# A change to a kernel

A Trainium2 kernel in Tile. Each change is traced through the code before it is run; then its result is given, and at the end why.

## The inputs

From the reference program:

~~~python
kernel_name = 'mk_xattn_ffn_d4_seqx_r8_09b288'
~~~

The reference program's inputs, by name, type and shape:

~~~text
x: float32 [4, 256, 256]
ctx_1024: float32 [4, 512, 128]
mask_BxS2_bf1: bool [4, 512]
L0_xattn_Wq: float32 [256, 256]
L0_xattn_bq: float32 [256]
L0_xattn_Wk: float32 [128, 256]
L0_xattn_bk: float32 [256]
L0_xattn_Wv: float32 [128, 256]
L0_xattn_bv: float32 [256]
L0_xattn_Wkv_dca: float32 [128, 512]
L0_xattn_bkv_dca: float32 [512]
L0_xattn_qn_w: float32 [16]
L0_xattn_qn_b: float32 [16]
L0_xattn_kn_w: float32 [16]
L0_xattn_kn_b: float32 [16]
L0_xattn_kn_dca_w: float32 [16]
L0_xattn_kn_dca_b: float32 [16]
L0_xattn_Wo: float32 [256, 256]
L0_xattn_bo: float32 [256]
L0_ffn_w_gate: float32 [256, 1024]
L0_ffn_w_up: float32 [256, 1024]
L0_ffn_w_down: float32 [1024, 256]
L1_xattn_Wq: float32 [256, 2048]
L1_xattn_Wk: float32 [128, 2048]
L1_xattn_Wv: float32 [128, 2048]
L1_xattn_Wo: float32 [2048, 256]
L1_xattn_gq: float32 [128]
L1_xattn_gk: float32 [128]
L1_ffn_in_gamma: float32 [256]
L1_ffn_in_beta: float32 [256]
L1_ffn_agg_w: float32 [256, 256]
L1_ffn_agg_b: float32 [256]
L1_ffn_pn_gamma: float32 [256]
L1_ffn_pn_beta: float32 [256]
L1_ffn_d1_w: float32 [256, 1024]
L1_ffn_d1_b: float32 [1024]
L1_ffn_d2_w: float32 [1024, 256]
L1_ffn_d2_b: float32 [256]
L1_ffn_bc_w: float32 [256, 256]
L1_ffn_bc_b: float32 [256]
L1_ffn_gate_w: float32 [256, 256]
L1_ffn_gate_b: float32 [256]
L1_ffn_out_gamma: float32 [256]
L1_ffn_out_beta: float32 [256]
L2_xattn_Wq: float32 [256, 2048]
L2_xattn_Wk: float32 [128, 1024]
L2_xattn_Wv: float32 [128, 1024]
L2_xattn_Wo: float32 [2048, 256]
L2_ffn_gate_w: float32 [64, 256]
L2_ffn_experts_w1: float32 [64, 176, 256]
L2_ffn_experts_w2: float32 [64, 256, 176]
L2_ffn_shared_gate_up: float32 [704, 256]
L2_ffn_shared_down: float32 [256, 352]
L3_xattn_Wq: float32 [256, 2048]
L3_xattn_Wk: float32 [128, 1024]
L3_xattn_Wv: float32 [128, 1024]
L3_xattn_Wo: float32 [2048, 256]
L3_ffn_gate_w: float32 [256, 32]
L3_ffn_w_gate: float32 [32, 256, 96]
L3_ffn_w_up: float32 [32, 256, 96]
L3_ffn_w_down: float32 [32, 96, 256]
~~~

## The kernel

This version passes the check below. Parts that the changes do not touch are left out, as marked.

~~~python
import math
from contextlib import ExitStack
import concourse.bass as bass
import concourse.tile as tile
from concourse import mybir
from concourse.masks import make_identity, make_upper_triangular
from concourse._compat import with_exitstack
F32 = mybir.dt.float32
U8 = mybir.dt.uint8
AF = mybir.ActivationFunctionType
ALU = mybir.AluOpType
AX = mybir.AxisListType
PSUM = bass.MemoryType.PSUM
DRAM = bass.MemoryType.DRAM
P = 128
B, S, D = 4, 256, 256
T = B * S
NT = T // P
NK = D // P
S2, DC = 512, 128
NKT = S2 // P
H = 16
CH = 512
NCH = T // CH
NEG = -1.0e30
LAYERS = ("a0", "f0", "a1", "f1", "a2", "f2", "a3", "f3")
def row(v, n):
    return v.unsqueeze(0).to_broadcast([n, v.shape[0]])
class Model:
    def __init__(self, ctx: ExitStack, tc: tile.TileContext, aps, out):
        self.tc, self.nc, self.aps, self.out = tc, tc.nc, aps, out
        nc = self.nc
        pool = lambda name, bufs, **kw: ctx.enter_context(tc.tile_pool(name=name, bufs=bufs, **kw))
        self.const = pool("const", 1)
        self.weights = pool("weights", 3)
        self.stats = pool("stats", 4)
        self.acts = pool("acts", 4)
        self.psum = pool("psum", 4, space=PSUM)
        self.dram = pool("dram", 1, space=DRAM)
        self.n_copies = 0
        self.ident = self.const.tile([P, P], F32, name="ident")
        make_identity(nc, self.ident)
        self.half = self.const.tile([P, H], F32, name="half")
        nc.gpsimd.memset(self.half, -0.5)
        self.x = []
        for i in range(NT):
            x = self.const.tile([P, D], F32, name=f"x{i}")
            nc.sync.dma_start(x, aps["x"][i * P : (i + 1) * P, :])
            self.x.append(x)
        self.ctxT = self.const.tile([P, B, S2], F32, name="ctxT")
        nc.sync.dma_start(self.ctxT, aps["ctxT"].rearrange("d (b s) -> d b s", b=B))
        self.ctx = self.const.tile([P, B, NKT, DC], F32, name="ctx")
        for b in range(B):
            self.transposed(self.ctx[:, b], [self.ctxT[:, b, kt * P : (kt + 1) * P] for kt in range(NKT)], f"ctx_{b}")
    def work(self, name):
        return self.psum.tile([P, 512], F32, tag="work", name=name)
    def held(self, name):
        return self.psum.tile([P, 512], F32, tag="held", name=name)
    def w8(self, shape, name):
        return self.weights.tile(shape, F32, tag="w8", name=name)
    def load(self, t, src):
        self.nc.sync.dma_start(t, src)
        return t
    def copy(self, out, in_):
        self.n_copies += 1
        if self.n_copies % 2:
            self.nc.scalar.copy(out, in_)
        else:
            self.nc.vector.tensor_copy(out, in_)
    def matmuls(self, out, pairs):
        last = len(pairs) - 1
        for n, (lhsT, rhs) in enumerate(pairs):
            self.nc.tensor.matmul(out, lhsT, rhs, start=n == 0, stop=n == last)
    def rsqrt(self, out, var, scale, eps, name):
        n = var.shape[-1]
        p = var.shape[0]
        t = self.stats.tile([P, H], F32, tag="rs", name=f"rs_{name}")
        self.nc.vector.tensor_scalar(t[:p, :n], var, scale, eps, ALU.mult, ALU.add)
        self.nc.gpsimd.tensor_tensor(out, t[:p, :n], self.half[:p, :n], ALU.pow)
    def normalize(self, out, x, eps, name):
        nc, p = self.nc, x.shape[0]
        st = self.stats.tile([P, 6], F32, tag="bn", name=f"bn_{name}")
        mv = self.stats.tile([P, 2], F32, tag="mv", name=f"mv_{name}")
        r = self.stats.tile([P, 1], F32, tag="rstd", name=f"rstd_{name}")
        nc.vector.bn_stats(st[:p], x)
        nc.vector.bn_aggr(mv[:p], st[:p])
        self.rsqrt(r[:p], mv[:p, 1:2], 1.0, eps, name)
        nc.vector.tensor_scalar(out, x, mv[:p, 0:1], r[:p], ALU.subtract, ALU.mult)
    def transposed(self, out, blocks, name):
        ps = self.held(f"tp_{name}")
        w = blocks[0].shape[0]
        for n, block in enumerate(blocks):
            self.nc.tensor.transpose(ps[:, n * w : (n + 1) * w], block, self.ident[:w, :w])
        self.copy(out, ps[:, : len(blocks) * w].rearrange("p (n w) -> p n w", w=w))
    def normed(self, tag, keep=None):
        xnT = []
        for c in range(NCH):
            xT = self.acts.tile([P, NK, CH], F32, tag="xnT", name=f"xnT_{tag}_{c}", bufs=2)
            for i in range(CH // P):
                n = c * (CH // P) + i
                if keep is None:
                    xn = self.acts.tile([P, D], F32, tag="xn", name=f"xn_{tag}_{n}", bufs=3)
                else:
                    xn = keep.tile([P, D], F32, tag="xn_kept", name=f"xn_{tag}_{n}", bufs=NT)
                    self.kept.append(xn)
                self.normalize(xn, self.x[n], 1e-5, f"{tag}_{n}")
                self.transposed(
                    xT[:, :, i * P : (i + 1) * P],
                    [xn[:, k * P : (k + 1) * P] for k in range(NK)],
                    f"{tag}_{n}",
                )
            xnT.append(xT)
        return xnT
    def tokens(self, xnT, k, at, n):
        c, at = divmod(at, CH)
        return xnT[c][:, k, at : at + n]
    def add_to_x(self, i, ps):
        self.nc.vector.tensor_tensor(self.x[i], self.x[i], ps, ALU.add)
    def a0(self):
        nc, aps, tc = self.nc, self.aps, self.tc
        HD, DCA = 16, 16
        MAIN = S2 - DCA
        G = 4
        NG = H // G
        SCALE = HD**-0.5
        EPS = 1e-6
        with tc.tile_pool(name="a0c", bufs=1) as cp, tc.tile_pool(name="a0", bufs=2) as p:
            wq = self.load(cp.tile([P, NK, D], F32, name="a0wq"), aps["L0_xattn_Wq"].rearrange("(k p) n -> p k n", p=P))
            wkv = cp.tile([P, 2, D], F32, name="a0wkv")
            nc.sync.dma_start(wkv[:, 0, :], aps["L0_xattn_Wk"])
            nc.sync.dma_start(wkv[:, 1, :], aps["L0_xattn_Wv"])
            wdca = cp.tile([P, H, 2, HD], F32, name="a0wdca")
# ... lines 133 to 135 left out
            wo = cp.tile([P, NG, D], F32, name="a0wo")
            nc.gpsimd.memset(wo, 0.0)
            wo_src = aps["L0_xattn_Wo"].rearrange("(g j d) n -> j d g n", g=NG, j=G)
            for j in range(G):
                nc.sync.dma_start(wo[32 * j : 32 * j + HD], wo_src[j])
            bq = self.load(cp.tile([P, D], F32, name="bq"), row(aps["L0_xattn_bq"], P))
            bo = self.load(cp.tile([P, D], F32, name="bo"), row(aps["L0_xattn_bo"], P))
            bkv = cp.tile([P, 2, D], F32, name="bkv")
# ... lines 144 to 146 left out
            bkv3 = cp.tile([P, H, 2, HD], F32, name="bkv3")
# ... lines 148 to 156 left out
            affine = cp.tile([P, 6], F32, name="affine")
# ... lines 158 to 161 left out
            q_affine = cp.tile([P, 2], F32, name="q_affine")
            nc.vector.tensor_scalar_mul(q_affine, affine[:, 0:2], SCALE)
            ctx3 = cp.tile([P, 2, B, P], F32, name="ctx3")
# ... lines 165 to 167 left out
            def head_norm(out, t, name):
                mean = p.tile([P, H], F32, tag="hmean", name=f"hm_{name}")
                nc.vector.tensor_reduce(mean, t, AX.X, ALU.add)
                nc.vector.tensor_scalar_mul(mean, mean, 1.0 / HD)
                cen = p.tile([P, H, HD], F32, tag="hcen", name=f"hc_{name}")
                nc.vector.tensor_tensor(cen, t, mean.unsqueeze(2).to_broadcast([P, H, HD]), ALU.subtract)
                sq = p.tile([P, H, HD], F32, tag="hsq", name=f"hs_{name}")
                nc.scalar.activation(sq, cen, AF.Square)
                var = p.tile([P, H], F32, tag="hvar", name=f"hv_{name}")
                nc.vector.tensor_reduce(var, sq, AX.X, ALU.add)
                r = p.tile([P, H], F32, tag="hr", name=f"hr_{name}")
                self.rsqrt(r, var, 1.0 / HD, EPS, name)
                nc.vector.tensor_tensor(out, cen, r.unsqueeze(2).to_broadcast([P, H, HD]), ALU.mult)
            def to_heads(pad, name):
                ps = self.held(f"th_{name}")
                flat = pad.rearrange("p h d -> p (h d)")
                for g in range(NG):
                    nc.tensor.transpose(ps[:, g * P : (g + 1) * P], flat[:, g * P : (g + 1) * P], self.ident)
                return ps.rearrange("p (g t) -> p g t", t=P)
            pads = []
            for n in range(3):
                pad = cp.tile([P, H, 2 * HD], F32, name=f"pad{n}")
# ... lines 190 to 193 left out
            for n in range(2):
                v = cp.tile([P, NKT, H, 2 * HD], F32, name=f"vpad{n}")
# ... lines 196 to 198 left out
            def prepare(b):
                nonlocal n_pads
                qT = p.tile([P, NG, S], F32, tag="qT", name=f"qT_{b}")
                for i in range(S // P):
# ... lines 203 to 205 left out
                    t = p.tile([P, D], F32, tag="q", name=f"q_{name}")
# ... lines 207 to 214 left out
                kT = p.tile([P, NG, S2], F32, tag="kT", name=f"kT_{b}")
                v = vs[b % 2]
                for kt in range(NKT):
# ... lines 218 to 226 left out
                    kv = p.tile([P, H, 2, HD], F32, tag="kv", name=f"kv_{name}")
# ... lines 228 to 245 left out
            def scores(b, h, i, qT, kT):
                g, r = h // G, slice(32 * (h % G), 32 * (h % G) + HD)
                name = f"a0_{b}_{h}_{i}"
                ps = self.work(f"sc_{name}")
                self.matmuls(ps, [(qT[r, g, i * P : (i + 1) * P], kT[r, g, :])])
                return self.softmax(p, ps, name, [(0, MAIN), (MAIN, S2)])
            prepared = prepare(0)
            for b in range(B):
                qT, kT, v = prepared
                cT = p.tile([P, NG, S], F32, tag="cT", name=f"cT_{b}", bufs=1)
                units = [(h, i) for h in range(H) for i in range(S // P)]
                weights, pending = {}, []
                def finish(h, i, pr):
                    if i == 0:
                        weights[h] = p.tile([P, NKT, S], F32, tag="PT", name=f"PT_{b}_{h}")
                    self.transposed(
                        weights[h][:, :, i * P : (i + 1) * P],
                        [pr[:, kt * P : (kt + 1) * P] for kt in range(NKT)], f"a0p_{b}_{h}_{i}",
                    )
                    if i == S // P - 1:
                        g, j = divmod(h, G)
                        if j == 0:
                            weights["out"] = self.held(f"pv_a0_{b}_{g}")
                        po = weights["out"]
                        self.matmuls(
                            po[32 * j : 32 * j + 32, :S], [(v[:, kt, h, :], weights[h][:, kt, :]) for kt in range(NKT)]
                        )
                        if j == G - 1:
                            self.copy(cT[:, g, :], po[:, :S])
# ... lines 275 to 288 left out
    def softmax(self, p, ps, name, parts, mask=None, valid=None):
        nc = self.nc
        pr = p.tile([P, S2], F32, tag="probs", name=f"pr_{name}", bufs=4)
        st = self.stats.tile([P, 3, len(parts)], F32, tag=f"sm{len(parts)}", name=f"sm_{name}")
# ... lines 293 to 308 left out
    def attend(self, p, tag, b, heads, share, qT, kT, v, outT, mask=None, valid=None):
        NI = S // P
        pending, weights = [], {}
        def finish(n, h, i, pr):
            m = n % share
            if m == 0 and i == 0:
                weights[0] = p.tile([P, NKT, share * S], F32, tag="PT", name=f"PT_{tag}_{b}_{h}")
            wT, at = weights[0], m * S + i * P
            self.transposed(
                wT[:, :, at : at + P], [pr[:, kt * P : (kt + 1) * P] for kt in range(NKT)], f"{tag}p_{b}_{h}_{i}"
            )
            if m == share - 1 and i == NI - 1:
                po = self.held(f"pv_{tag}_{b}_{h}")
                self.matmuls(po[:, : share * S], [(v(h, kt), wT[:, kt, :]) for kt in range(NKT)])
                self.copy(
                    outT[:, h + 1 - share : h + 1, :], po[:, : share * S].rearrange("p (h t) -> p h t", h=share)
                )
# ... lines 326 to 332 left out
        for unit in pending:
            finish(*unit)
    def project_out(self, tag, b, outT, wo):
        for i in range(S // P):
            ps = self.work(f"o_{tag}_{b}_{i}")
            self.matmuls(ps[:, :D], [(outT[:, h, i * P : (i + 1) * P], wo[:, h, :]) for h in range(H)])
            self.add_to_x(b * (S // P) + i, ps[:, :D])
    def f0(self):
        nc, aps, tc = self.nc, self.aps, self.tc
        I = 1024
        NI = I // P
        Q = I // 4
# ... lines 345 to 347 left out
        with tc.tile_pool(name="f0", bufs=2) as p:
            xnT = self.normed("f0")
            def hidden(i):
                h = p.tile([P, I], F32, tag="h", name=f"h_{i}")
                for n in range(I // 512):
# ... lines 353 to 356 left out
                    g = p.tile([P, 512], F32, tag="g", name=f"gs_{i}_{n}")
                    nc.scalar.activation(g, pg, AF.Silu)
                    nc.vector.tensor_tensor(h[:, cols], pu, g, ALU.mult)
                mag = p.tile([P, I], F32, tag="mag", name=f"mag_{i}")
# ... lines 361 to 363 left out
                for m in range(3):
                    c = p.tile([P, 3 - m, Q], F32, tag=f"c{m}", name=f"c{m}_{i}")
# ... lines 366 to 368 left out
                total = p.tile([P, 4, Q], F32, tag="total", name=f"tot_{i}")
# ... lines 370 to 384 left out
            def down(i, h):
                hT = p.tile([P, NI, P], F32, tag="hT", name=f"hT_{i}")
                for n in range(0, NI, 4):
                    self.transposed(
                        hT[:, n : n + 4, :], [h[:, m * P : (m + 1) * P] for m in range(n, n + 4)], f"f0_{i}_{n}"
                    )
                ps = self.held(f"d_{i}")
                self.matmuls(ps[:, :D], [(hT[:, n, :], wd[:, n, :]) for n in range(NI)])
                self.add_to_x(i, ps[:, :D])
            before = None
            for i in range(NT):
                h = hidden(i)
                if before is not None:
                    down(i - 1, before)
                before = h
            down(NT - 1, before)
    def a1(self):
        nc, aps, tc = self.nc, self.aps, self.tc
        HD = 128
        HG = 4
        EPS = 1e-5
        wk, wv = self.w8([P, H * HD], "a1wk"), self.w8([P, H * HD], "a1wv")
        self.load(wk, aps["L1_xattn_Wk"])
        self.load(wv, aps["L1_xattn_Wv"])
        with tc.tile_pool(name="a1c", bufs=1) as cp, tc.tile_pool(name="a1", bufs=2) as p:
            wq = cp.tile([P, NK, H * HD], F32, name="a1wq")
            self.load(wq, aps["L1_xattn_Wq"].rearrange("(k p) n -> p k n", p=P))
            wo = self.load(cp.tile([P, H, D], F32, name="a1wo"), aps["L1_xattn_Wo"].rearrange("(h p) n -> p h n", p=P))
            g = cp.tile([P, 2], F32, name="gqk")
            nc.sync.dma_start(g[:, 0:1], aps["L1_xattn_gq"].unsqueeze(1))
            nc.sync.dma_start(g[:, 1:2], aps["L1_xattn_gk"].unsqueeze(1))
            nc.vector.tensor_scalar_mul(g[:, 0:1], g[:, 0:1], 1.0 / math.sqrt(HD))
            xnT = self.normed("a1")
            def head_rms(ps, outT, gain, name):
                sq = p.tile([P, HG * HD], F32, tag="sq", name=f"sq_{name}")
                nc.scalar.activation(sq, ps, AF.Square)
                ss = self.stats.tile([P, HG], F32, tag="ss", name=f"ss_{name}")
                nc.vector.tensor_reduce(ss, sq.rearrange("p (h d) -> p h d", h=HG), AX.X, ALU.add)
                r = self.stats.tile([P, HG], F32, tag="rr", name=f"rr_{name}")
                self.rsqrt(r, ss, 1.0 / HD, EPS, name)
                n = p.tile([P, HG, HD], F32, tag="nrm", name=f"nrm_{name}")
                nc.vector.tensor_tensor(
                    n, ps.rearrange("p (h d) -> p h d", h=HG), r.unsqueeze(2).to_broadcast([P, HG, HD]), ALU.mult
                )
                pt = self.held(f"t_{name}")
                for h in range(HG):
                    nc.tensor.transpose(pt[:, h * P : (h + 1) * P], n[:, h, :], self.ident)
                nc.scalar.mul(outT, pt.rearrange("p (h t) -> p h t", h=HG), gain)
            def prepare(b, hg):
                cols = slice(hg * HG * HD, (hg + 1) * HG * HD)
                qT = p.tile([P, HG, S], F32, tag="qT", name=f"qT1_{b}_{hg}")
                kT = p.tile([P, HG, S2], F32, tag="kT", name=f"kT1_{b}_{hg}")
                v = p.tile([P, NKT, HG * HD], F32, tag="v", name=f"v1_{b}_{hg}")
                for i in range(S // P):
                    name = f"a1q_{b}_{hg}_{i}"
                    ps = self.work(f"ps_{name}")
                    self.matmuls(ps, [(self.tokens(xnT, k, b * S + i * P, P), wq[:, k, cols]) for k in range(NK)])
                    head_rms(ps, qT[:, :, i * P : (i + 1) * P], g[:, 0:1], name)
                for kt in range(NKT):
                    name = f"a1k_{b}_{hg}_{kt}"
                    at = slice(kt * P, (kt + 1) * P)
                    ps = self.work(f"ps_{name}")
                    self.matmuls(ps, [(self.ctxT[:, b, at], wk[:, cols])])
                    head_rms(ps, kT[:, :, at], g[:, 1:2], name)
                    pv = self.work(f"pv_{name}")
                    self.matmuls(pv, [(self.ctxT[:, b, at], wv[:, cols])])
                    self.copy(v[:, kt, :], pv)
                return qT, kT, v
            groups = [(b, hg) for b in range(B) for hg in range(H // HG)]
            prepared = prepare(*groups[0])
            for n, (b, hg) in enumerate(groups):
# ... lines 456 to 458 left out
                if hg == 0:
                    outT = p.tile([P, H, S], F32, tag="outT", name=f"outT1_{b}", bufs=1)
                h0 = hg * HG
                self.attend(
                    p, "a1", b, range(h0, h0 + HG), 1,
                    lambda h: qT[:, h - h0, :], lambda h: kT[:, h - h0, :],
                    lambda h, kt: v[:, kt, (h - h0) * HD : (h - h0 + 1) * HD], outT,
                )
                if hg == H // HG - 1:
                    self.project_out("a1", b, outT, wo)
    def weight_products(self, tag, layer, wqk, wvo):
        nc, aps, tc = self.nc, self.aps, self.tc
        HD, KV = 128, 8
        SHARE = H // KV
        with tc.tile_pool(name=f"{tag}st", bufs=2) as st:
            for name, half in (("k", 0), ("v", 1)):
                w = self.load(st.tile([P, KV * HD], F32, tag="w", name=f"{tag}w{name}"), aps[f"{layer}_xattn_W{name}"])
                wT = st.tile([P, KV, DC], F32, tag="wT", name=f"{tag}w{name}T")
                for n in range(0, KV, 4):
                    self.transposed(wT[:, n : n + 4, :], [w[:, m * HD : (m + 1) * HD] for m in range(n, n + 4)],
                                    f"{tag}w{name}_{n}")
                if half == 0:
                    wq_src = aps[f"{layer}_xattn_Wq"].rearrange("(k p) n -> p k n", p=P)
                    for hk in range(0, KV, 2):
                        wq = self.load(st.tile([P, NK, 2 * SHARE * HD], F32, tag="wq", name=f"{tag}wq_{hk}"),
                                       wq_src[:, :, hk * SHARE * HD : (hk + 2) * SHARE * HD])
                        wqT = st.tile([P, NK, 2 * SHARE, P], F32, tag="wqT", name=f"{tag}wqT_{hk}")
                        for k in range(NK):
                            self.transposed(wqT[:, k], [wq[:, k, m * HD : (m + 1) * HD] for m in range(2 * SHARE)],
                                            f"{tag}wq_{hk}_{k}")
                            ps = self.work(f"{tag}wqk_{hk}_{k}")
                            for m in range(2 * SHARE):
                                self.matmuls(ps[:, m * DC : (m + 1) * DC], [(wqT[:, k, m, :], wT[:, hk + m // SHARE, :])])
                            nc.scalar.mul(
                                wqk[:, k, hk * SHARE : (hk + 2) * SHARE, :],
                                ps.rearrange("p (h d) -> p h d", d=DC), 1.0 / math.sqrt(HD),
                            )
                else:
                    wo_src = aps[f"{layer}_xattn_Wo"].rearrange("(h p) n -> p h n", p=P)
                    for hk in range(0, KV, 2):
                        wo = self.load(st.tile([P, 2 * SHARE, D], F32, tag="wo", name=f"{tag}wo_{hk}"),
                                       wo_src[:, hk * SHARE : (hk + 2) * SHARE, :])
                        for m in range(2):
                            h0 = (hk + m) * SHARE
                            ps = self.work(f"{tag}wvo_{hk}_{m}")
                            self.matmuls(ps, [(wT[:, hk + m, :], wo[:, m * SHARE : (m + 1) * SHARE, :])])
                            self.copy(wvo[:, h0 : h0 + SHARE, :], ps.rearrange("p (h n) -> p h n", n=D))
    def gqa(self, tag, layer):
        nc, aps, tc = self.nc, self.aps, self.tc
        NI = S // P
        with tc.tile_pool(name=f"{tag}w", bufs=1) as wp, ExitStack() as later:
            wqk = wp.tile([P, NK, H, DC], F32, name=f"{tag}wqk")
            wvo = wp.tile([P, H, D], F32, name=f"{tag}wvo")
            self.weight_products(tag, layer, wqk, wvo)
            p = later.enter_context(tc.tile_pool(name=tag, bufs=2))
            xnT = self.normed(tag)
            def masks(b):
                m8 = p.tile([P, S2], U8, tag="m8", name=f"m8_{tag}_{b}")
                nc.sync.dma_start(m8, aps["mask"][b : b + 1, :].to_broadcast([P, S2]))
                mask = p.tile([P, S2], F32, tag="mask", name=f"mask_{tag}_{b}")
                nc.vector.tensor_copy(mask, m8)
                valid = p.tile([P, 1], F32, tag="valid", name=f"valid_{tag}_{b}")
                nc.vector.tensor_reduce(valid, mask, AX.X, ALU.max)
                nc.vector.tensor_scalar(mask, mask, 1.0, -NEG, ALU.subtract, ALU.mult)
                return mask, valid
            def queries(b, h):
                ps = self.work(f"q_{tag}_{b}_{h}")
                for m in range(2):
                    self.matmuls(
                        ps[:, m * S : (m + 1) * S],
                        [(wqk[:, k, h + m, :], self.tokens(xnT, k, b * S, S)) for k in range(NK)],
                    )
                qT = p.tile([P, 2, S], F32, tag="qT", name=f"qT_{tag}_{b}_{h}", bufs=3)
                nc.scalar.copy(qT, ps.rearrange("p (m t) -> p m t", m=2))
                return qT
            def probabilities(b, h, i, qT, mask):
                name = f"{tag}_{b}_{h}_{i}"
                ps = self.work(f"sc_{name}")
                self.matmuls(ps, [(qT[:, h % 2, i * P : (i + 1) * P], self.ctxT[:, b, :])])
                pr = p.tile([P, S2], F32, tag="probs", name=f"pr_{name}", bufs=6)
                st = self.stats.tile([P, 2], F32, tag="sm_g", name=f"sm_{name}", bufs=6)
                nc.vector.tensor_tensor_reduce(pr, ps, mask, -1.0, -3 * NEG, ALU.add, ALU.min, accum_out=st[:, 0:1])
                nc.scalar.activation(pr, pr, AF.Exp, bias=st[:, 0:1], scale=-1.0, accum_out=st[:, 1:2])
                return pr, st
            def finish(b, h, i, pr, st, valid):
                nc.vector.reciprocal(st[:, 0:1], st[:, 1:2])
                nc.vector.tensor_scalar(pr, pr, st[:, 0:1], valid, ALU.mult, ALU.mult)
                if h % 2 == 0 and i == 0:
                    self.wT = p.tile([P, NKT, 2, S], F32, tag="PT", name=f"PT_{tag}_{b}_{h}")
                self.transposed(
                    self.wT[:, :, h % 2, i * P : (i + 1) * P],
                    [pr[:, kt * P : (kt + 1) * P] for kt in range(NKT)], f"{tag}p_{b}_{h}_{i}",
                )
                if h % 2 == 1 and i == NI - 1:
                    po = self.held(f"pv_{tag}_{b}_{h}")
                    self.matmuls(
                        po, [(self.ctx[:, b, kt, :], self.wT[:, kt].rearrange("p h t -> p (h t)")) for kt in range(NKT)]
                    )
                    self.copy(outT[b][:, h - 1 : h + 1, :], po.rearrange("p (h t) -> p h t", h=2))
                    if h == H - 1:
                        self.project_out(tag, b, outT[b], wvo)
            groups = [(b, h) for b in range(B) for h in range(0, H, 2)]
            outT, pending = {}, []
            qT, (mask, valid) = queries(*groups[0]), masks(0)
            for n, (b, h0) in enumerate(groups):
                if h0 == 0:
                    outT[b] = p.tile([P, H, S], F32, tag="outT", name=f"outT_{tag}_{b}")
                if n + 1 < len(groups):
                    nb, nh = groups[n + 1]
                    following = queries(nb, nh), (masks(nb) if nh == 0 else (mask, valid))
                for h in (h0, h0 + 1):
                    for i in range(NI):
                        pending.append((b, h, i, *probabilities(b, h, i, qT, mask), valid))
# ... lines 572 to 576 left out
    def a2(self):
        self.gqa("a2", "L2")
    def a3(self):
        self.gqa("a3", "L3")
    def f1(self):
        nc, aps, tc = self.nc, self.aps, self.tc
        HID, STEPS = 1024, 4
        NH = HID // P
        EPS = 1e-6
        w = self.w8([P, 3, NK, D], "f1w")
        for n, name in enumerate(("agg", "bc", "gate")):
            nc.sync.dma_start(w[:, n], aps[f"L1_ffn_{name}_w"].rearrange("(k p) n -> p k n", p=P))
        d1 = self.load(self.w8([P, NK, HID], "f1d1"), aps["L1_ffn_d1_w"].rearrange("(k p) n -> p k n", p=P))
        d2 = self.load(self.w8([P, NH, D], "f1d2"), aps["L1_ffn_d2_w"].rearrange("(k p) n -> p k n", p=P))
        with tc.tile_pool(name="f1c", bufs=1) as cp, tc.tile_pool(name="f1", bufs=2) as p:
            rows = {}
            for name in ("in_gamma", "in_beta", "agg_b", "pn_gamma", "pn_beta", "d2_b"):
                rows[name] = self.load(cp.tile([B, D], F32, name=name), row(aps[f"L1_ffn_{name}"], B))
            for name in ("bc_b", "gate_b", "out_gamma", "out_beta"):
                rows[name] = self.load(cp.tile([P, D], F32, name=name), row(aps[f"L1_ffn_{name}"], P))
            d1b = self.load(cp.tile([P, NH], F32, name="d1b"), aps["L1_ffn_d1_b"].rearrange("(n p) -> p n", p=P))
            self.kept = []
            xnT = self.normed("f1", keep=cp)
            xn = self.kept
            last = cp.tile([B, D], F32, name="last")
            for b in range(B):
                nc.sync.dma_start(last[b : b + 1, :], xn[(b + 1) * (S // P) - 1][P - 1 : P, :])
            def layer_norm(out, x, gamma, beta, name):
                self.normalize(out, x, EPS, name)
                nc.vector.tensor_tensor(out, out, gamma, ALU.mult)
                nc.vector.tensor_tensor(out, out, beta, ALU.add)
            def columns(x, name):
                xT = p.tile([P, NK, B], F32, tag="xT", name=f"xT_{name}")
                self.transposed(xT, [x[:, k * P : (k + 1) * P] for k in range(NK)], name)
                return xT
            t = p.tile([B, D], F32, tag="t", name="t_in")
            layer_norm(t, last, rows["in_gamma"], rows["in_beta"], "f1in")
            tT = columns(t, "f1in")
            thought = cp.tile([B, D], F32, name="thought")
            ps = self.held("agg")
            self.matmuls(ps[:B, :D], [(tT[:, k, :], w[:, 0, k, :]) for k in range(NK)])
            nc.vector.tensor_tensor(thought, ps[:B, :D], rows["agg_b"], ALU.add)
            for step in range(STEPS):
                t = p.tile([B, D], F32, tag="t", name=f"t_{step}")
                layer_norm(t, thought, rows["pn_gamma"], rows["pn_beta"], f"f1_{step}")
                tT = columns(t, f"f1_{step}")
                ps = self.held(f"d1_{step}")
                for n in range(NH):
                    self.matmuls(
# ... lines 626 to 628 left out
                hid = p.tile([P, NH, B], F32, tag="hid", name=f"hid_{step}")
# ... lines 630 to 633 left out
                act = p.tile([P, NH, B], F32, tag="act", name=f"act_{step}")
                nc.scalar.activation(act, hid, AF.Gelu)
                ps = self.held(f"d2_{step}")
# ... lines 637 to 639 left out
            thT = columns(thought, "f1th")
            for b in range(B):
                same = p.tile([P, NK, P], F32, tag="same", name=f"same_{b}")
                nc.vector.tensor_copy(same, thT[:, :, b : b + 1].to_broadcast([P, NK, P]))
                ps = self.held(f"bc_{b}")
                self.matmuls(ps[:, :D], [(same[:, k, :], w[:, 1, k, :]) for k in range(NK)])
                spread = p.tile([P, D], F32, tag="spread", name=f"spread_{b}")
                nc.vector.tensor_tensor(spread, ps[:, :D], rows["bc_b"], ALU.add)
                for i in range(b * (S // P), (b + 1) * (S // P)):
                    ps = self.work(f"gate_{i}")
                    self.matmuls(ps[:, :D], [(self.tokens(xnT, k, i * P, P), w[:, 2, k, :]) for k in range(NK)])
                    gate = p.tile([P, D], F32, tag="gate", name=f"gate_{i}")
                    nc.vector.tensor_tensor(gate, ps[:, :D], rows["gate_b"], ALU.add)
                    nc.scalar.activation(gate, gate, AF.Sigmoid)
                    o = p.tile([P, D], F32, tag="o", name=f"o_{i}")
# ... lines 655 to 658 left out
    def route(self, p, tag, xnT, w, E, K, capacity=None):
        nc = self.nc
        combT = p.tile([E, T], F32, name=f"{tag}combT", bufs=1)
        PAD = 8 - K
        if capacity is not None:
            ones = p.tile([P, P], F32, name=f"{tag}ones", bufs=1)
            nc.gpsimd.memset(ones, 1.0)
            before = p.tile([P, P], F32, name=f"{tag}before", bufs=1)
            make_upper_triangular(nc, before, 1.0, diag=False)
            taken = p.tile([P, E], F32, name=f"{tag}taken", bufs=1)
            nc.gpsimd.memset(taken, 0.0)
        for i in range(NT):
            name = f"{tag}_{i}"
            ps = self.work(f"r_{name}")
            self.matmuls(ps[:, :E], [(self.tokens(xnT, k, i * P, P), w[:, k, :]) for k in range(NK)])
            st = self.stats.tile([P, 5], F32, tag="route", name=f"st_{name}")
            pr = p.tile([P, E + PAD], F32, tag="pr", name=f"pr_{name}")
            nc.vector.tensor_reduce(st[:, 0:1], ps[:, :E], AX.X, ALU.max, negate=True)
            nc.scalar.activation(pr[:, :E], ps[:, :E], AF.Exp, bias=st[:, 0:1], accum_out=st[:, 1:2])
            nc.vector.reciprocal(st[:, 2:3], st[:, 1:2])
            nc.vector.tensor_scalar_mul(pr[:, :E], pr[:, :E], st[:, 2:3])
            if PAD:
                nc.vector.memset(pr[:, E:], 2.0)
            top = p.tile([P, 8], F32, tag="top", name=f"top_{name}")
            nc.vector.max(top, pr)
            left = p.tile([P, E + PAD], F32, tag="left", name=f"left_{name}")
            nc.vector.match_replace(left, top, pr, -1.0)
            comb = p.tile([P, E], F32, tag="comb", name=f"comb_{name}")
            nc.vector.scalar_tensor_tensor(
                comb, left[:, :E], 0.0, pr[:, :E], ALU.is_lt, ALU.mult, accum_out=st[:, 3:4]
            )
            nc.vector.reciprocal(st[:, 4:5], st[:, 3:4])
            nc.vector.tensor_scalar_mul(comb, comb, st[:, 4:5])
            if capacity is not None:
                chosen = p.tile([P, E], F32, tag="chosen", name=f"chosen_{name}")
                nc.vector.tensor_scalar(chosen, left[:, :E], 0.0, None, ALU.is_lt)
                place = self.work(f"place_{name}")
                self.matmuls(place[:, :E], [(before, chosen), (ones, taken)])
                nc.vector.scalar_tensor_tensor(
                    comb, place[:, :E], float(capacity), comb, ALU.is_lt, ALU.mult
                )
                nc.vector.tensor_tensor(taken, taken, chosen, ALU.add)
            pt = self.work(f"ct_{name}")
            nc.tensor.transpose(pt[:E, :P], comb, self.ident)
            self.copy(combT[:, i * P : (i + 1) * P], pt[:E, :P])
        comb = self.dram.tile([E, T], F32, name=f"{tag}comb")
        nc.sync.dma_start(comb, combT)
        return comb
    def spread_rows(self, p, tag, comb, at, inner):
        cb = p.tile([P, T], F32, tag="cb", name=f"cb_{tag}_{at}", bufs=3)
        n = 0
        while n < P:
            e, r = divmod(at + n, inner)
            m = min(inner - r, P - n)
            self.nc.sync.dma_start(cb[n : n + m, :], comb[e : e + 1, :].to_broadcast([m, T]))
            n += m
        return cb
    def accumulate(self, tag, jobs):
        nc = self.nc
        acc = [[self.held(f"acc_{tag}_{c}_{f}") for f in range(NK)] for c in range(NCH)]
        pending, n = [], [0] * NCH
        def down(c, wd, h):
            for f in range(NK):
                nc.tensor.matmul(
                    acc[c][f], wd[:, f * P : (f + 1) * P], h, start=n[c] == 0, stop=n[c] == len(jobs) - 1
                )
            n[c] += 1
# ... lines 726 to 731 left out
        for unit in pending:
            down(*unit)
        return acc
    def add_features(self, p, tag, acc):
        for c in range(NCH):
            y = []
            for f in range(NK):
                t = p.tile([P, CH], F32, tag="y", name=f"y_{tag}_{c}_{f}")
                self.copy(t, acc[c][f])
                y.append(t)
            for i in range(CH // P):
                pt = self.work(f"yt_{tag}_{c}_{i}")
                for f in range(NK):
                    self.nc.tensor.transpose(pt[:, f * P : (f + 1) * P], y[f][:, i * P : (i + 1) * P], self.ident)
                self.add_to_x(c * (CH // P) + i, pt[:, :D])
    def f2(self):
        nc, aps, tc = self.nc, self.aps, self.tc
        E, I, K = 64, 176, 6
        SH = 2 * I
        GR = 8
        NJ = E * I // P
        sgu = self.w8([P, NK, 2 * SH], "f2sgu")
        self.load(sgu, aps["L2_sguT"].rearrange("(k p) n -> p k n", p=P))
        ns = -(-SH // P)
        sd = self.w8([P, ns, D], "f2sd")
# ... lines 757 to 759 left out
        w1 = aps["L2_w1T"].rearrange("(k p) n -> p k n", p=P)
        w2 = aps["L2_w2T"].rearrange("(j p) n -> p j n", p=P)
        with tc.tile_pool(name="f2", bufs=2) as p:
            gw = p.tile([P, NK, E], F32, name="f2gw", bufs=1)
            self.load(gw, aps["L2_gwT"].rearrange("(k p) n -> p k n", p=P))
            xnT = self.normed("f2")
            comb = self.route(p, "f2", xnT, gw, E, K)
            def shared(n):
                m = min(P, SH - n * P)
                def hidden(c):
                    pg, pu = self.work(f"sg_{n}_{c}"), self.work(f"su_{n}_{c}")
                    for ps, at in ((pg, n * P), (pu, SH + n * P)):
                        self.matmuls(ps[:m], [(sgu[:, k, at : at + m], xnT[c][:, k, :]) for k in range(NK)])
                    g = p.tile([P, CH], F32, tag="g", name=f"sgs_{n}_{c}", bufs=3)
                    nc.scalar.activation(g[:m], pg[:m], AF.Silu)
                    h = p.tile([P, CH], F32, tag="h", name=f"sh_{n}_{c}", bufs=3)
                    nc.vector.tensor_tensor(h[:m], pu[:m], g[:m], ALU.mult)
                    return h[:m]
                return lambda: (hidden, sd[:m, n, :])
            loaded = {}
            def routed(j):
                def job():
                    if j % GR == 0:
                        loaded["w1"] = self.load(p.tile([P, NK, GR * P], F32, tag="w1", name=f"f2w1_{j}"), w1[:, :, j * P : (j + GR) * P])
                        loaded["w2"] = self.load(p.tile([P, GR, D], F32, tag="w2", name=f"f2w2_{j}"), w2[:, j : j + GR, :])
                    w1j, w2j = loaded["w1"], loaded["w2"]
                    at = (j % GR) * P
                    cb = self.spread_rows(p, "f2", comb, j * P, I)
                    def hidden(c):
                        ps = self.work(f"e_{j}_{c}")
                        self.matmuls(ps, [(w1j[:, k, at : at + P], xnT[c][:, k, :]) for k in range(NK)])
                        g = p.tile([P, CH], F32, tag="g", name=f"g_{j}_{c}", bufs=3)
                        nc.scalar.activation(g, ps, AF.Silu)
                        h = p.tile([P, CH], F32, tag="h", name=f"h_{j}_{c}", bufs=3)
                        nc.vector.tensor_tensor(h, g, cb[:, c * CH : (c + 1) * CH], ALU.mult)
                        return h
                    return hidden, w2j[:, j % GR, :]
                return job
            acc = self.accumulate("f2", [shared(n) for n in range(ns)] + [routed(j) for j in range(NJ)])
            self.add_features(p, "f2", acc)
    def f3(self):
        nc, aps, tc = self.nc, self.aps, self.tc
        E, I, K = 32, 96, 8
        CAP = 2 * (T * K // E)
        GR = 8
        NJ = E * I // P
# ... lines 806 to 808 left out
        with tc.tile_pool(name="f3", bufs=2) as p:
            gw = p.tile([P, NK, E], F32, name="f3gw", bufs=1)
            self.load(gw, aps["L3_ffn_gate_w"].rearrange("(k p) n -> p k n", p=P))
            xnT = self.normed("f3")
            comb = self.route(p, "f3", xnT, gw, E, K, CAP)
            loaded = {}
            def routed(j):
                def job():
                    if j % GR == 0:
                        cols = slice(j * P, (j + GR) * P)
                        loaded["g"] = self.load(p.tile([P, NK, GR * P], F32, tag="wg", name=f"f3wg_{j}"), wg[:, :, cols])
                        loaded["u"] = self.load(p.tile([P, NK, GR * P], F32, tag="wu", name=f"f3wu_{j}"), wu[:, :, cols])
                        loaded["d"] = self.load(p.tile([P, GR, D], F32, tag="wd", name=f"f3wd_{j}"), wd[:, j : j + GR, :])
                    wgj, wuj, wdj = loaded["g"], loaded["u"], loaded["d"]
                    at = (j % GR) * P
                    cb = self.spread_rows(p, "f3", comb, j * P, I)
                    def hidden(c):
                        pg, pu = self.work(f"g3_{j}_{c}"), self.work(f"u3_{j}_{c}")
                        for ps, w in ((pg, wgj), (pu, wuj)):
                            self.matmuls(ps, [(w[:, k, at : at + P], xnT[c][:, k, :]) for k in range(NK)])
                        g = p.tile([P, CH], F32, tag="g", name=f"gs3_{j}_{c}", bufs=3)
                        nc.scalar.activation(g, pg, AF.Silu)
                        nc.gpsimd.tensor_tensor(g, g, cb[:, c * CH : (c + 1) * CH], ALU.mult)
                        h = p.tile([P, CH], F32, tag="h", name=f"h3_{j}_{c}", bufs=3)
                        nc.vector.tensor_tensor(h, pu, g, ALU.mult)
                        return h
                    return hidden, wdj[:, j % GR, :]
                return job
            acc = self.accumulate("f3", [routed(j) for j in range(NJ)])
            self.add_features(p, "f3", acc)
    def store(self):
        for i in range(NT):
            self.nc.sync.dma_start(self.out[i * P : (i + 1) * P, :], self.x[i])
@with_exitstack
def kernel_body(ctx: ExitStack, tc: tile.TileContext, aps, out, layers=LAYERS):
    model = Model(ctx, tc, aps, out)
    for layer in layers:
        getattr(model, layer)()
    model.store()
_AS_GIVEN = (
# ... lines 849 to 874 left out
def kernel(**inputs):
# ... lines 876 to 880 left out
    arrays, aps = {}, {}
    for name, a in _laid_out(inputs).items():
        arrays[f"in_{name}_dram"] = a
        aps[name] = nc.dram_tensor(
            f"in_{name}_dram", a.shape, _mybir.dt.from_np(a.dtype), kind="ExternalInput"
        ).ap()
    out = nc.dram_tensor("out_0_dram", (T, D), F32, kind="ExternalOutput").ap()
# ... lines 888 to 892 left out
~~~

## The check

Each version is built for the chip and then run in the instruction-level simulator with its race detector on. The run must end, and the outputs must be finite and agree with the reference within bounds. A version can fail by a data race, a semaphore race, a deadlock, NaN or inf, wrong values, a read of memory that it has not written, or a refusal by the build. The simulator fills memory that was never written with NaN and refuses most reads of bytes that still belong to an earlier tile. Tile gives a tile its slot at its first write; tiles of one tag take their slots in the order in which the code first writes them, while other ready work may be reordered; a deadlock over slots is found when the kernel is built.

## Change 1, to the kernel above

~~~diff
--- before.py
+++ after.py
@@ -24,8 +24,14 @@
 NCH = T // CH
 NEG = -1.0e30
 LAYERS = ("a0", "f0", "a1", "f1", "a2", "f2", "a3", "f3")
+LAYER_OF = {"a2": "L2", "a3": "L3"}
 def row(v, n):
     return v.unsqueeze(0).to_broadcast([n, v.shape[0]])
+def drain(steps, n=None):
+    while n is None or n > 0:
+        if next(steps, "end") == "end":
+            return
+        n = None if n is None else n - 1
 class Model:
     def __init__(self, ctx: ExitStack, tc: tile.TileContext, aps, out):
         self.tc, self.nc, self.aps, self.out = tc, tc.nc, aps, out
@@ -33,11 +39,13 @@
         pool = lambda name, bufs, **kw: ctx.enter_context(tc.tile_pool(name=name, bufs=bufs, **kw))
         self.const = pool("const", 1)
         self.weights = pool("weights", 3)
+        self.products = pool("products", 1)
         self.stats = pool("stats", 4)
         self.acts = pool("acts", 4)
         self.psum = pool("psum", 4, space=PSUM)
         self.dram = pool("dram", 1, space=DRAM)
         self.n_copies = 0
+        self.ready = None
         self.ident = self.const.tile([P, P], F32, name="ident")
         make_identity(nc, self.ident)
         self.half = self.const.tile([P, H], F32, name="half")
@@ -466,51 +474,56 @@
                 )
                 if hg == H // HG - 1:
                     self.project_out("a1", b, outT, wo)
-    def weight_products(self, tag, layer, wqk, wvo):
-        nc, aps, tc = self.nc, self.aps, self.tc
+    def weight_products(self, st, tag):
+        nc, aps = self.nc, self.aps
+        layer = LAYER_OF[tag]
         HD, KV = 128, 8
         SHARE = H // KV
-        with tc.tile_pool(name=f"{tag}st", bufs=2) as st:
-            for name, half in (("k", 0), ("v", 1)):
-                w = self.load(st.tile([P, KV * HD], F32, tag="w", name=f"{tag}w{name}"), aps[f"{layer}_xattn_W{name}"])
-                wT = st.tile([P, KV, DC], F32, tag="wT", name=f"{tag}w{name}T")
-                for n in range(0, KV, 4):
-                    self.transposed(wT[:, n : n + 4, :], [w[:, m * HD : (m + 1) * HD] for m in range(n, n + 4)],
-                                    f"{tag}w{name}_{n}")
-                if half == 0:
-                    wq_src = aps[f"{layer}_xattn_Wq"].rearrange("(k p) n -> p k n", p=P)
-                    for hk in range(0, KV, 2):
-                        wq = self.load(st.tile([P, NK, 2 * SHARE * HD], F32, tag="wq", name=f"{tag}wq_{hk}"),
-                                       wq_src[:, :, hk * SHARE * HD : (hk + 2) * SHARE * HD])
-                        wqT = st.tile([P, NK, 2 * SHARE, P], F32, tag="wqT", name=f"{tag}wqT_{hk}")
-                        for k in range(NK):
-                            self.transposed(wqT[:, k], [wq[:, k, m * HD : (m + 1) * HD] for m in range(2 * SHARE)],
-                                            f"{tag}wq_{hk}_{k}")
-                            ps = self.work(f"{tag}wqk_{hk}_{k}")
-                            for m in range(2 * SHARE):
-                                self.matmuls(ps[:, m * DC : (m + 1) * DC], [(wqT[:, k, m, :], wT[:, hk + m // SHARE, :])])
-                            nc.scalar.mul(
-                                wqk[:, k, hk * SHARE : (hk + 2) * SHARE, :],
-                                ps.rearrange("p (h d) -> p h d", d=DC), 1.0 / math.sqrt(HD),
-                            )
+        wqk = self.products.tile([P, NK, H, DC], F32, tag="wqk", name=f"{tag}wqk")
+        wvo = self.products.tile([P, H, D], F32, tag="wvo", name=f"{tag}wvo")
+        self.wqk, self.wvo = wqk, wvo
+        wq_src = aps[f"{layer}_xattn_Wq"].rearrange("(k p) n -> p k n", p=P)
+        wo_src = aps[f"{layer}_xattn_Wo"].rearrange("(h p) n -> p h n", p=P)
+        for name in "kv":
+            w = self.load(st.tile([P, KV * HD], F32, tag="w", name=f"{tag}w{name}"), aps[f"{layer}_xattn_W{name}"])
+            wT = st.tile([P, KV, DC], F32, tag="wT", name=f"{tag}w{name}T")
+            for n in range(0, KV, 4):
+                self.transposed(wT[:, n : n + 4, :], [w[:, m * HD : (m + 1) * HD] for m in range(n, n + 4)],
+                                f"{tag}w{name}_{n}")
+                yield
+            for hk in range(0, KV, 2):
+                h0 = hk * SHARE
+                if name == "k":
+                    wq = self.load(st.tile([P, NK, 2 * SHARE * HD], F32, tag="wq", name=f"{tag}wq_{hk}"),
+                                   wq_src[:, :, h0 * HD : (h0 + 2 * SHARE) * HD])
+                    wqT = st.tile([P, NK, 2 * SHARE, P], F32, tag="wqT", name=f"{tag}wqT_{hk}")
+                    for k in range(NK):
+                        self.transposed(wqT[:, k], [wq[:, k, m * HD : (m + 1) * HD] for m in range(2 * SHARE)],
+                                        f"{tag}wq_{hk}_{k}")
+                        yield
+                    for k in range(NK):
+                        ps = self.work(f"{tag}wqk_{hk}_{k}")
+                        for m in range(2 * SHARE):
+                            self.matmuls(ps[:, m * DC : (m + 1) * DC], [(wqT[:, k, m, :], wT[:, hk + m // SHARE, :])])
+                        nc.scalar.mul(wqk[:, k, h0 : h0 + 2 * SHARE, :], ps.rearrange("p (h d) -> p h d", d=DC),
+                                      1.0 / math.sqrt(HD))
+                        yield
                 else:
-                    wo_src = aps[f"{layer}_xattn_Wo"].rearrange("(h p) n -> p h n", p=P)
-                    for hk in range(0, KV, 2):
-                        wo = self.load(st.tile([P, 2 * SHARE, D], F32, tag="wo", name=f"{tag}wo_{hk}"),
-                                       wo_src[:, hk * SHARE : (hk + 2) * SHARE, :])
-                        for m in range(2):
-                            h0 = (hk + m) * SHARE
-                            ps = self.work(f"{tag}wvo_{hk}_{m}")
-                            self.matmuls(ps, [(wT[:, hk + m, :], wo[:, m * SHARE : (m + 1) * SHARE, :])])
-                            self.copy(wvo[:, h0 : h0 + SHARE, :], ps.rearrange("p (h n) -> p h n", n=D))
-    def gqa(self, tag, layer):
+                    wo = self.load(st.tile([P, 2 * SHARE, D], F32, tag="wq", name=f"{tag}wo_{hk}"),
+                                   wo_src[:, h0 : h0 + 2 * SHARE, :])
+                    for m in range(2):
+                        ps = self.work(f"{tag}wvo_{hk}_{m}")
+                        self.matmuls(ps, [(wT[:, hk + m, :], wo[:, m * SHARE : (m + 1) * SHARE, :])])
+                        self.copy(wvo[:, h0 + m * SHARE : h0 + (m + 1) * SHARE, :], ps.rearrange("p (h n) -> p h n", n=D))
+                        yield
+    def gqa(self, tag):
         nc, aps, tc = self.nc, self.aps, self.tc
         NI = S // P
-        with tc.tile_pool(name=f"{tag}w", bufs=1) as wp, ExitStack() as later:
-            wqk = wp.tile([P, NK, H, DC], F32, name=f"{tag}wqk")
-            wvo = wp.tile([P, H, D], F32, name=f"{tag}wvo")
-            self.weight_products(tag, layer, wqk, wvo)
-            p = later.enter_context(tc.tile_pool(name=tag, bufs=2))
+        if self.ready != tag:
+            with tc.tile_pool(name=f"{tag}st", bufs=2) as st:
+                drain(self.weight_products(st, tag))
+        with tc.tile_pool(name=tag, bufs=2) as p:
+            wqk, wvo = self.wqk, self.wvo
             xnT = self.normed(tag)
             def masks(b):
                 m8 = p.tile([P, S2], U8, tag="m8", name=f"m8_{tag}_{b}")
@@ -575,9 +588,9 @@
             for unit in pending:
                 finish(*unit)
     def a2(self):
-        self.gqa("a2", "L2")
+        self.gqa("a2")
     def a3(self):
-        self.gqa("a3", "L3")
+        self.gqa("a3")
     def f1(self):
         nc, aps, tc = self.nc, self.aps, self.tc
         HID, STEPS = 1024, 4
@@ -588,7 +601,9 @@
             nc.sync.dma_start(w[:, n], aps[f"L1_ffn_{name}_w"].rearrange("(k p) n -> p k n", p=P))
         d1 = self.load(self.w8([P, NK, HID], "f1d1"), aps["L1_ffn_d1_w"].rearrange("(k p) n -> p k n", p=P))
         d2 = self.load(self.w8([P, NH, D], "f1d2"), aps["L1_ffn_d2_w"].rearrange("(k p) n -> p k n", p=P))
-        with tc.tile_pool(name="f1c", bufs=1) as cp, tc.tile_pool(name="f1", bufs=2) as p:
+        with tc.tile_pool(name="f1c", bufs=1) as cp, tc.tile_pool(name="f1", bufs=2) as p, tc.tile_pool(name="f1st", bufs=2) as st:
+            products = self.weight_products(st, "a2")
+            self.ready = "a2"
             rows = {}
             for name in ("in_gamma", "in_beta", "agg_b", "pn_gamma", "pn_beta", "d2_b"):
                 rows[name] = self.load(cp.tile([B, D], F32, name=name), row(aps[f"L1_ffn_{name}"], B))
@@ -611,6 +626,7 @@
                 return xT
             t = p.tile([B, D], F32, tag="t", name="t_in")
             layer_norm(t, last, rows["in_gamma"], rows["in_beta"], "f1in")
+            drain(products, 4)
             tT = columns(t, "f1in")
             thought = cp.tile([B, D], F32, name="thought")
             ps = self.held("agg")
@@ -619,6 +635,7 @@
             for step in range(STEPS):
                 t = p.tile([B, D], F32, tag="t", name=f"t_{step}")
                 layer_norm(t, thought, rows["pn_gamma"], rows["pn_beta"], f"f1_{step}")
+                drain(products, 4)
                 tT = columns(t, f"f1_{step}")
                 ps = self.held(f"d1_{step}")
                 for n in range(NH):
@@ -633,10 +650,12 @@
                 )
                 act = p.tile([P, NH, B], F32, tag="act", name=f"act_{step}")
                 nc.scalar.activation(act, hid, AF.Gelu)
+                drain(products, 2)
                 ps = self.held(f"d2_{step}")
                 self.matmuls(ps[:B, :D], [(act[:, n, :], d2[:, n, :]) for n in range(NH)])
                 nc.vector.tensor_tensor(thought, thought, ps[:B, :D], ALU.add)
                 nc.vector.tensor_tensor(thought, thought, rows["d2_b"], ALU.add)
+            drain(products)
             thT = columns(thought, "f1th")
             for b in range(B):
                 same = p.tile([P, NK, P], F32, tag="same", name=f"same_{b}")
@@ -759,7 +778,9 @@
             nc.sync.dma_start(sd[:m, n, :], aps["L2_sdT"][n * P : n * P + m, :])
         w1 = aps["L2_w1T"].rearrange("(k p) n -> p k n", p=P)
         w2 = aps["L2_w2T"].rearrange("(j p) n -> p j n", p=P)
-        with tc.tile_pool(name="f2", bufs=2) as p:
+        with tc.tile_pool(name="f2", bufs=2) as p, tc.tile_pool(name="f2st", bufs=2) as st:
+            products = self.weight_products(st, "a3")
+            self.ready = "a3"
             gw = p.tile([P, NK, E], F32, name="f2gw", bufs=1)
             self.load(gw, aps["L2_gwT"].rearrange("(k p) n -> p k n", p=P))
             xnT = self.normed("f2")
@@ -779,6 +800,8 @@
             loaded = {}
             def routed(j):
                 def job():
+                    if j % 3 == 2:
+                        drain(products, 1)
                     if j % GR == 0:
                         loaded["w1"] = self.load(p.tile([P, NK, GR * P], F32, tag="w1", name=f"f2w1_{j}"), w1[:, :, j * P : (j + GR) * P])
                         loaded["w2"] = self.load(p.tile([P, GR, D], F32, tag="w2", name=f"f2w2_{j}"), w2[:, j : j + GR, :])
~~~

### Trace

1. Hunks in order.
 - `LAYER_OF` and `drain` are added. `drain` calls `next` n times, or until the end.
 - `__init__` gains pool `products` (bufs 1, SBUF) and `self.ready`.
 - `weight_products` becomes a generator over pool `st` with tags `w`, `wT`, `wq` (now also for `wo`) and `wqT`. Its results go to tags `wqk` and `wvo`, and it uses PSUM tags `held` (through `transposed`) and `work`.
 - `gqa` reads `self.wqk` and `self.wvo`, and skips preparation when `self.ready == tag`.
 - `a2` and `a3` change their arguments.
 - `f1` opens `f1st`, starts the a2 generator and drains it at 4, 4 and 2 steps, then fully.
 - `f2` opens `f2st`, starts the a3 generator and drains one step in each routed job with `j % 3 == 2`.

2. Number of steps. The "k" half yields 2 after the `wT` blocks, then 4 values of `hk` times (2 transposes + 2 products) = 16, so 18. The "v" half yields 2, then 4 × 2 = 8, so 10. The total is 28. In `f1`, 4 + 4·(4+2) = 28, and the final `drain(products)` only reaches the end. In `f2`, NJ = 64·176/128 = 88, and j = 2, 5, …, 86 makes 29 calls. All 28 steps are traced, so no part of `wqk` or `wvo` is left unwritten.

3. Does `gqa` read the right tiles? The generator body starts at its first `next`, where `self.wqk, self.wvo = wqk, wvo` is set. In `f1` that is before a2, and in `f2` before a3. Each ready flag matches its tag. The a3 tiles share the single slot per tag with the a2 ones, whose last reads are in `a2`'s `queries` and `project_out`, traced before `f2`. The slot dependency orders the rewrite after those reads.

4. Index check. In the "v" half, `wvo[:, h0 + m * SHARE : h0 + (m + 1) * SHARE, :]` with h0 = hk·2 equals the old `(hk + m) * SHARE`. The last trip, hk = 6 and m = 1, covers heads 14 and 15. For `wqk`, `h0 : h0 + 2 * SHARE` at hk = 6 is 12:16. `wq` is [P, 2, 512] and `wo` is [P, 4, 256], both 4096 bytes per partition, so the merged tag is sound. Splitting the k loop keeps `wqT` complete before the products read it, and one `wqT` tile serves one `hk`.

5. Space. `products` adds 16384 + 16384 = 32768 bytes for the whole kernel. The a1 layer is the tight place.
 - const: 512 + 64 + 8192·3 = 25152. weights: 3·8192 = 24576. products: 32768. acts: 8192 + 3072 = 11264. Small stats tags at 32-byte padding: about 1472.
 - a1c: 16384 + 16384 + 32 = 32800.
 - a1: `sq` 4096, `nrm` 4096, `qT` 8192, `kT` 16384, `v` 16384, `outT` 16384, `probs` 8192, `PT` 8192, giving 81920.
 - The sum is 209952, against 208 KiB = 212992 as the Trainium skill's SBUF page counts usable bytes on trn2. About 3 KiB remains over the printed tiles. Parts of `attend` and `softmax` are omitted, so this closes only for the printed tiles. `f2` adds 32 KiB of staging to smaller pools and stays well below.

6. PSUM in `f1`. `transposed` takes `ps = self.held(f"tp_{name}")`, and a `held` tile is freed once its copy has read it. At `drain(products, 4)` before `tT = columns(...)` no other held tile is open across the drain. At `drain(products, 2)` the earlier `d1_{step}` tile feeds `hid`, and `d2_{step}` is requested after the drain. Four slots suffice, and each interleaved step runs from inputs already in its past.

7. PSUM in `f2`. The psum pool has bufs 4 for each of two tags of one 2 KiB bank, so `work` and `held` fill all 8 banks. `accumulate` opens `acc = [[self.held(...) for f in range(NK)] for c in range(NCH)]`, which is 2 × 2 = 4 held tiles. They take every held slot once `down` has written them. The final matmul comes at `n[c] == len(jobs) - 1`, that is job 91 (3 shared + 88 routed), and their readers are the copies `self.copy(t, acc[c][f])` in `add_features`. Does a step drained inside a routed job need a fifth held slot?

8. It does. The first step (j = 2) calls `self.transposed(wT[:, n : n + 4, :], ...)`, which writes `tp_a3wk_0` from tag `held`. Steps 1 to 4 (j = 2, 5, 8, 11) are all transposes; so are the first two of each later `hk` group in the "k" half, and steps 19 and 20 (j = 56, 59). The calling loop of `accumulate` is left out, so how far `down` lags is unseen. If the first transposes came before the accumulators' first writes, they could get through. However, `h` rotates through bufs=3 and its only consumer is `down`, so a lag of tens of jobs is unlikely. By j = 56 the four accumulators are very likely written and unfinished.

9. Could the scheduler defer those transposes until `acc` is released? Only if nothing needed for finishing the accumulation stands behind them. Step 5 (j = 14) writes `ps = self.work("a3wqk_0_0")` from `wqT` and `wT`, which come from the held transposes. Tag `work` is first written in code order, so `e_14_c` and every later `e_j_c` stand behind it. Even if the early "k" transposes slip through, step 21 (j = 62) takes `work` for `a3wvo_0_0`, which reads the v-half `wT` built by steps 19 and 20. `e_62_0` stands behind that one.

10. The cycle: `tp_...` waits for a held slot. The slot is released after the `add_features` copies, which wait for the last `acc` matmul. That matmul waits for the later `h`, which reads a later `e_j_c`. The first write of `e_j_c` follows `a3wqk` or `a3wvo` in the `work` order, which waits on the data passed through `tp_...`. Reordering other ready work does not open it.

11. Does the baseline share this shape? In `f2` the transposes of `normed` come before `accumulate`, `route` takes its `ct_` tile from `work`, and `yt_` in `add_features` also uses `work`. Nothing requested `held` between the first and last accumulator use, so the cycle is new.

12. Weighing. Step counts, indices, names and the shared product slots are sound, and the a1 space sum is tight but fits in what is printed. The held-slot cycle in `f2` exists on every schedule and would be found while the kernel is built, before any value is computed. The forecast is a deadlock over the four `held` PSUM slots.

Verdict before the run: it deadlocks (chance of passing: 4 in 100).

### Result

The version deadlocked.

~~~text
DeadlockException: Deadlock detected!
Tile a3wq_4_13076 (needed by I-13077, InstDMACopy from kernel.py::70) is waiting for a slot of tag 'wq' of pool 'f2st' (bufs=2); all of that tag's slots are held by a3wq_0_12514, a3wq_2_12797.
Tile tp_a3wk_0_12378 (needed by I-12379, InstMatmult from kernel.py::101) is waiting for a slot of tag 'held' of pool 'psum' (bufs=4); all of that tag's slots are held by acc_f2_0_0_12254, acc_f2_0_1_12255, acc_f2_1_0_12256, acc_f2_1_1_12257.
Tile f2w1_24_12894 (needed by I-12895, InstDMACopy from kernel.py::70) is waiting for a slot of tag 'w1' of pool 'f2' (bufs=2); all of that tag's slots are held by f2w1_16_12704, f2w1_8_12523.
Tile f2w2_24_12896 (needed by I-12897, InstDMACopy from kernel.py::70) is waiting for a slot of tag 'w2' of pool 'f2' (bufs=2); all of that tag's slots are held by f2w2_16_12706, f2w2_8_12525.
Tile cb_f2_2176_12735 (needed by I-12736, InstDMACopy from kernel.py::732) is waiting for a slot of tag 'cb' of pool 'f2' (bufs=3); all of that tag's slots are held by cb_f2_1792_12663, cb_f2_1920_12683, cb_f2_2048_12708.
If the tiles on a line above must be live at the same time, raise bufs= for their tag or give some of them another tag.
  line 911, in kernel: with _tile.TileContext(nc) as tc:
~~~

## Trying a fix

Steps 7 and 8 found it: tp_a3wk_0 waits for tag held (bufs=4), filled by acc_f2_0_0 to acc_f2_1_1. The transposes in weight_products need PSUM slots released during accumulation. Tag work supplies them; raising bufs= would exceed eight banks.

~~~diff
--- before.py
+++ after.py
@@ -95,6 +95,6 @@
         self.rsqrt(r[:p], mv[:p, 1:2], 1.0, eps, name)
         nc.vector.tensor_scalar(out, x, mv[:p, 0:1], r[:p], ALU.subtract, ALU.mult)
-    def transposed(self, out, blocks, name):
-        ps = self.held(f"tp_{name}")
+    def transposed(self, out, blocks, name, take=None):
+        ps = (take or self.held)(f"tp_{name}")
         w = blocks[0].shape[0]
         for n, block in enumerate(blocks):
@@ -490,5 +490,5 @@
             for n in range(0, KV, 4):
                 self.transposed(wT[:, n : n + 4, :], [w[:, m * HD : (m + 1) * HD] for m in range(n, n + 4)],
-                                f"{tag}w{name}_{n}")
+                                f"{tag}w{name}_{n}", take=self.work)
                 yield
             for hk in range(0, KV, 2):
@@ -500,5 +500,5 @@
                     for k in range(NK):
                         self.transposed(wqT[:, k], [wq[:, k, m * HD : (m + 1) * HD] for m in range(2 * SHARE)],
-                                        f"{tag}wq_{hk}_{k}")
+                                        f"{tag}wq_{hk}_{k}", take=self.work)
                         yield
                     for k in range(NK):
~~~

Each preparation step then takes one work tile, whose copy frees it from inputs traced earlier, so no slot wait points forward. The wq, w1, w2 and cb waits should clear with it. Steps precede a job's own work tiles, and f1 holds none across its drains. PSUM and SBUF totals stay unchanged. The remaining risk is the a1 space sum, about 3 KiB under 212992 bytes, and the left-out loop of accumulate. Chance of passing: 88 in 100.

The patched version passed the check.

The patched version passed, so the run bears out that the four-slot cycle is gone and no other fault that the check can find stood behind it; it was not run on a chip. The patch cures the fault and keeps the interleaving in `f1` and `f2`. It gives up the use of `held` for these transposes, in `f1` too, so all preparation steps now share the four `work` slots.

## Why change 1 failed

A slot is free only after its tile's last use, so a step placed between the first and last use of tiles that fill a tag must not need a slot of that tag when each of their last uses waits for something that stands behind the step. A step that nothing of the kind waits on could be put off until a slot is free. The rule comes from the checker's stated slot rules and the message. Before the change, `weight_products` ran inside `gqa`, with no accumulator open, so its `held` transposes always found slots that would be released.

On a chip. The build stops while the instructions are being ordered, so no program exists and nothing reaches a chip.

The trace in hindsight. Steps 7 to 10 decided it, and they hold. The recount agrees: 18 + 10 = 28 steps, 29 calls in `f2`, 91 jobs, and 209952 bytes for the printed tiles in a1. Step 8 rests partly on the left-out loop of `accumulate` for how far `down` lags; the message settles that all four accumulators already held their slots. Step 5's open doubt over space in a1 is settled by the patched version, which changes no SBUF tile and passed.

To carry over. When preparation work is interleaved into a loop that accumulates in PSUM, count the slots of each tag that the long-lived accumulators hold against those the inserted steps request, helper functions included. Then check whether a later tile of a shared tag stands behind those steps.
